# A change to a kernel

A Trainium2 kernel in raw Bass. Each change is traced through the code before it is run; then its result is given, and at the end why.

## The inputs

The reference program's inputs, by name, type and shape:

~~~text
x: float32 [12500, 128]
src: int32 [200000]
dst: int32 [200000]
edge_attr_4: float32 [200000, 4]
edge_attr_64: float32 [200000, 64]
edge_weight: float32 [200000]
node_vec1: float32 [12500, 1]
L0_gnn_W_self: float32 [128, 128]
L0_gnn_b_self: float32 [128]
L0_gnn_W_neigh: float32 [128, 128]
L0_gnn_b_neigh: float32 [128]
L0_gnn_scale: float32 [256]
L0_gnn_offset: float32 [256]
L1_gnn_W_sc0: float32 [32, 32]
L1_gnn_W_sc1: float32 [32, 32]
L1_gnn_W_l1_0: float32 [32, 32]
L1_gnn_W_l1_1: float32 [32, 32]
L1_gnn_W_fc1: float32 [64, 64]
L1_gnn_W_fc2: float32 [64, 128]
L1_gnn_W_l2_A0: float32 [32, 32]
L1_gnn_W_l2_B0: float32 [32, 32]
L1_gnn_W_l2_C1: float32 [32, 32]
L1_gnn_W_l2_D1: float32 [32, 32]
L1_gnn_W_l3_A: float32 [32, 1]
L1_gnn_W_l3_B: float32 [32, 1]
~~~

## The kernel

This version passes the check below. Parts that the changes do not touch are left out, as marked.

~~~python
import concourse.bass as bass
from concourse import mybir
from contextlib import ExitStack
F32 = mybir.dt.float32
I32 = mybir.dt.int32
ALU = mybir.AluOpType
ACT = mybir.ActivationFunctionType
AX = mybir.AxisListType
P = 128
N = 12500
E = 200000
D = 128
MUL = 32
EF = 64
TH = 4
HE = P * TH
TS = 2 * TH
SG = 2 * HE
NSG = -(-E // SG)
# ... lines 20 to 22 left out
NH = 2 * NSG
IDLE = TWICE // HE * TH
W = 40
NT = max(N + W + 4, -(-N // 512) * 512)
FAR = 1.0e6
NP = P
CB = 4
# ... lines 30 to 40 left out
UN = 4
TR = 4
HC = 2
HB = NP * HC
NHB = -(-N // HB)
HLAST = (N - (NHB - 1) * HB) // HC
def sweep(eng, body, first, last, lo, hi, ring=UN):
# ... lines 48 to 54 left out
def at(s, q, j, back, ring=UN):
    return s - back, q + (j - back) // ring, (j - back) % ring
def settle(eng, mark):
    eng.sem_inc(mark, 1)
def done(eng, signal, step, back=0):
    if not isinstance(step, int) or step >= back:
        eng.wait_ge(signal, step - back + 1)
def uses(eng, signal, rnd, each):
    if not isinstance(rnd, int) or rnd > 0:
        eng.wait_ge(signal, rnd * each)
def refine(dve, v, r0, t, r, steps, m):
    dve.scalar_tensor_tensor(out=t[:, 0, :], in0=r0, scalar=-0.5, in1=v, op0=ALU.mult, op1=ALU.mult).then_inc(steps, 1)
    dve.wait_ge(steps, m * 3 + 1)
    dve.tensor_tensor(t[:, 1, :], t[:, 0, :], r0, ALU.mult).then_inc(steps, 1)
    dve.wait_ge(steps, m * 3 + 2)
    dve.scalar_tensor_tensor(out=r, in0=t[:, 1, :], scalar=1.5, in1=r0, op0=ALU.add, op1=ALU.mult).then_inc(steps, 1)
    dve.wait_ge(steps, m * 3 + 3)
def graph_layers(nc, a, out):
    with ExitStack() as ctx:
        def sb(name, shape, dt=F32):
            return ctx.enter_context(nc.sbuf_tensor(name, shape, dt))
        def sem(name):
            return ctx.enter_context(nc.semaphore(name))
        def bank(name, shape, scope):
            return scope.enter_context(nc.psum_tensor(name, shape, F32))
# ... lines 80 to 89 left out
        base_i = sb("base_i", [1, NH], I32)
        upto = sb("upto", [P, TH, P])
        spare = sb("spare", [P, 2, TH])
        npass_i = sb("npass_i", [1, 1], I32)
        nsum_i = sb("nsum_i", [1, 1], I32)
        iota_f = sb("iota_f", [P, P])
        ident = sb("ident", [P, P])
        ones = sb("ones", [P, P])
        self_wT = sb("self_wT", [P, D])
        neigh_wT = sb("neigh_wT", [P, D])
# ... lines 100 to 106 stand in the diff
        attr_s = sb("attr_s", [NP, NB * CB])
        attr_h = sb("attr_h", [NP, NHB * HC])
        ZPART = NPAD * D // P // ZSPLIT
        assert ZPART * ZSPLIT * P == NPAD * D
        early = ctx.enter_context(ExitStack())
        offs = early.enter_context(nc.sbuf_tensor("offs_s", [P, D], F32))
        zeros = early.enter_context(nc.sbuf_tensor("zeros", [P, ZPART], F32))
        dst0 = early.enter_context(nc.sbuf_tensor("dst0", [P, NH, TH], F32))
# ... lines 115 to 122 stand in the diff
        e64_p = early.enter_context(nc.sbuf_tensor("e64_first", [P, NPRE, TS, EF], F32))
        first_ld = [sem(f"first_groups_ld{i}") for i in range(NPRE)]
        with ExitStack() as s0:
            def tmp(name, shape, dt=F32):
                return s0.enter_context(nc.sbuf_tensor(name, shape, dt))
# ... lines 128 to 147 left out
            ps_w = bank("ps_w", [P, 2, D], s0)
# ... lines 149 to 162 left out
            with nc.Block() as block:
                @block.sync
                def _(sp):
# ... lines 166 to 170 left out
                    for g in range(NPRE):
# ... lines 172 to 174 left out
                        sp.dma_start(srow_p[:, g, :],
                                     a["src"][of_g].rearrange("(o e) -> o e", o=1).to_broadcast([P, SG])).then_inc(first_ld[g], 16)
# ... lines 177 to 192 left out
                    sp.dma_start(attr_r[NB - 1:NB, 0:PLAST, :].rearrange("b p c -> b (p c)"),
                                 a["node_vec1"][(NB - 1) * BN:N].rearrange("(b n) o -> b (n o)", b=1)).then_inc(wts_in, 16)
                    sp.dma_start(attr_rh[0:NHB - 1, :, :].rearrange("b p c -> b (p c)"),
                                 a["node_vec1"][0:(NHB - 1) * HB].rearrange("(b n) o -> b (n o)", b=NHB - 1)).then_inc(wts_in, 16)
                    sp.dma_start(attr_rh[NHB - 1:NHB, 0:HLAST, :].rearrange("b p c -> b (p c)"),
                                 a["node_vec1"][(NHB - 1) * HB:N].rearrange("(b n) o -> b (n o)", b=1)).then_inc(wts_in, 16)
# ... lines 199 to 208 left out
                def _(pool):
# ... lines 210 to 216 left out
                    pool.memset(ident[:, :], 0.0).then_inc(idn, 1)
# ... lines 218 to 224 left out
                def _(dve):
                    step = 0
                    def link(ins):
                        nonlocal step
                        step += 1
                        ins.then_inc(step0, 1)
                        dve.wait_ge(step0, step)
# ... lines 232 to 247 left out
                    dve.tensor_tensor(diag[:, :, :], ident[0:98, None, 0:98].to_broadcast([98, 4, 98]),
                                      ext[:, 0, :, None].to_broadcast([98, 4, 98]), ALU.mult).then_inc(diag_d, 1)
                    dve.tensor_reduce(span1[:, :], span[:, :], AX.X, ALU.max).then_inc(span_d, 1)
# ... lines 251 to 294 left out
                def _(pe):
# ... lines 296 to 305 left out
                    pe.transpose(ps_s[:, :], span1[:, :], ident[0:98, 0:98]).then_inc(span_t, 1)
# ... lines 307 to 329 left out
        def live_sg(s):
            return not isinstance(s, int) or 0 <= s < NSG
        def live_self(b):
            return not isinstance(b, int) or 0 <= b < NHB
        assert NHB * UN == NSG
        with ExitStack() as s2:
            def tmp(name, shape, dt=F32):
                return s2.enter_context(nc.sbuf_tensor(name, shape, dt))
            def sem(name):
                return s2.enter_context(nc.semaphore(name))
# ... lines 340 to 345 left out
            hot = tmp("hot0", [P, 2, TS, W])
# ... lines 347 to 386 left out
            w_in, w_scaled = sem("late_w_in"), sem("late_w_scaled")
            s_keep = sem("self_keep")
            s_tr, s_xT, s_mm, s_relu = sem("self_tr"), sem("self_xT"), sem("self_mm"), sem("self_relu")
            s_stat, s_var, s_cen, s_hn, s_add, s_sd = (sem("self_stat"), sem("self_var"), sem("self_cen"), sem("self_hn"),
                                                       sem("self_add"), sem("self_sd"))
# ... lines 392 to 397 stand in the diff
                return q if j < NPRE else q + 1
            assert IDLE == TH
            npass = nc.values_load(npass_i[0:1, 0:1], min_val=1, max_val=N // W + 1)
            with nc.Fori(0, npass):
                with nc.Block() as block:
                    @block.sync
                    def _(sp):
                        def loads(s, q, j):
                            b0 = sp.value_load(near_i[0:1, bass.ds(s * 2, 1)], min_val=0, max_val=N - W)
                            b1 = sp.value_load(near_i[0:1, bass.ds(s * 2 + 1, 1)], min_val=0, max_val=N - W)
# ... lines 408 to 412 left out
                            if not is_first(s):
                                sp.dma_start(src_s[:, j, :].rearrange("p (h k) -> p h k", h=2),
                                             edges_of(a["src"], e0, False)).then_inc(ld[j], 16)
                                sp.dma_start(srow_s[:, j, :],
                                             a["src"][bass.ds(e0, SG)].rearrange("(o e) -> o e", o=1).to_broadcast([P, SG])).then_inc(ld[j], 16)
                                sp.dma_start(ew_s[:, j, :].rearrange("p (h k) -> p h k", h=2),
                                             edges_of(a["edge_weight"], e0, False)).then_inc(ld[j], 16)
                            sp.dma_start(xw_s[:, j, 0, :], a["x"][bass.ds(b0, W), :]).then_inc(xw_ld[j], 16)
                            sp.dma_start(xw_s[:, j, 1, :], a["x"][bass.ds(b1, W), :]).then_inc(xw_ld[j], 16)
# ... lines 422 to 429 left out
                        def late_weights():
                            n = 0
                            def put(to, fro):
                                nonlocal n
                                sp.dma_start(to, fro).then_inc(w_in, 16)
                                n += 16
                            for r in range(2):
                                put(fc2_w[EF * r:EF * (r + 1), D * r:D * (r + 1)], a["L1_gnn_W_fc2"])
# ... lines 438 to 453 stand in the diff
                            if live_sg(s):
                                loads(s, q, j)
                                if j == 2:
                                    done(sp, s_xT, q, 1)
# ... lines 458 to 460 left out
                            if j == 3 and live_self(q - 2):
# ... lines 462 to 470 left out
                        for i in range(UN):
                            sp.wait_ge(hid_st[i], 16 * len(range(i, NSG, UN)))
                        sp.wait_ge(res_st, 16 * NHB)
                    @block.vector
                    def _(dve):
                        def self_statistics(b):
# ... lines 477 to 486 left out
                            dve.tensor_scalar(var[:, :], mv[:, :, 1], 1e-9, None, ALU.add).then_inc(s_var, 1)
                        def self_result(b):
# ... lines 489 to 497 left out
                            dve.tensor_tensor(hn[:, :, :], hn[:, :, :], vecs[0:NP, 0, None, :].to_broadcast([NP, HC, D]),
                                              ALU.mult).then_inc(s_hn, 1)
                            done(dve, s_hn, b)
                            done(dve, s_keep, b)
                            dve.tensor_tensor(hn[:, :, :], hn[:, :, :], x_keep[:, :, :], ALU.add).then_inc(s_add, 1)
                            done(dve, s_add, b)
                            uses(dve, res_st, b, 16)
# ... lines 505 to 525 stand in the diff
                                edge_part(s, q, j)
                            else:
                                hidden(s, q, j)
                            if isinstance(s, int) and s == NSG - 1:
                                late_weights()
                            if j == 1 and live_self(q - 1):
                                self_statistics(q - 1)
                            if j == 2 and live_self(q - 1):
                                self_result(q - 1)
                        def hidden(s, q, j):
                            m, r, i = at(s, q, j, 1)
                            if live_sg(m):
                                done(dve, e_sig, m)
                                uses(dve, hid_st[i], r, 16)
                                dve.scalar_tensor_tensor(out=hid[:, i, :, :], in0=sig[:, i % 2, :, :], scalar=1.679,
                                                         in1=ps_h[:, :, :], op0=ALU.mult, op1=ALU.mult).then_inc(e_hid, 1)
                        def edge_part(s, q, j):
# ... lines 543 to 562 left out
                            for t in range(TS):
                                hf, i = t // TH, t % TH
# ... lines 565 to 580 left out
                            dve.scalar_tensor_tensor(out=away[:, 1, :], in0=upon[:, :], scalar=1.0, in1=away[:, 0, :],
                                                     op0=ALU.is_gt, op1=ALU.mult).then_inc(n_away2, 1)
                            done(dve, n_away2, s)
                            done(dve, n_scat, s, 3)
                            dve.tensor_tensor(to_i[:, j, :], away[:, 1, :], srcf[:, :], ALU.add).then_inc(n_to, 1)
                        dve.tensor_copy(ps_upto[:, :, :], upto[:, :, :]).then_inc(n_upto, 1)
                        sweep(dve, body, 0, NSG + 3, 8, 192)
                        dve.tensor_scalar(base[:, :], base[:, :], float(W), None, ALU.add).then_inc(n_bases, 1)
# ... lines 589 to 591 left out
                        dve.tensor_scalar(near0[:, :], base[:, :], float(N - W), None, ALU.min).then_inc(n_bases, 1)
                        dve.wait_ge(n_bases, 3)
                        dve.scalar_tensor_tensor(out=dst0[:, :, :], in0=past[:, :, :], scalar=FAR, in1=dst0[:, :, :],
                                                 op0=ALU.mult, op1=ALU.add).then_inc(n_bases, 1)
# ... lines 596 to 651 left out
                    def _(act):
                        def body(s, q, j):
                            m, r, i = at(s, q, j, 1)
                            if live_sg(m):
# ... lines 656 to 659 left out
                                act.copy(vals[:, i, TH:TS, :], ps_v[1][:, :, :]).then_inc(n_vals, 1)
                            if live_sg(s):
# ... lines 662 to 664 left out
                                act.copy(eT[:, k, :, :], ps_t[:, :, :]).then_inc(e_eT, 1)
# ... lines 666 to 668 left out
                                act.copy(near[:, k, TH:TS, :], ps_n[1][:, :, :]).then_inc(n_near, 1)
# ... lines 670 to 672 left out
                            if j == 3 and live_self(q):
                                uses(act, x_ld, q + 1, 16)
                                done(act, s_add, q, 1)
                                act.copy(x_keep[:, :, :], x_in[:, :, :]).then_inc(s_keep, 1)
                                done(act, s_tr, q)
                                done(act, s_mm, q, 1)
                                act.copy(xT[:, :, :], ps_self[:, 0, :, 0:NP]).then_inc(s_xT, 1)
# ... lines 680 to 689 left out
                    def _(pool):
                        def body(s, q, j):
                            done(pool, n_to, s)
                            done(pool, n_vals, s)
                            for hf in range(2):
                                if hf == 0 and isinstance(s, int) and s == NSG - 1:
                                    continue
                                if isinstance(s, int) and s == 0:
                                    pool.wait_ge(z_st[hf], 16 * ZSPLIT)
                                else:
                                    pool.wait_ge(added[hf], s * TH * 16)
                                settle(pool, n_scat if hf == 1 else passed)
                                for t in range(hf * TH, (hf + 1) * TH):
                                    pool.indirect_dma_start(
                                        out=sums_d[hf], out_offset=bass.IndirectOffsetOnAxis(ap=to_i[:, j, t:t + 1], axis=0),
                                        in_=vals[:, j, t, :], in_offset=None, compute_op=ALU.add).then_inc(added[hf], 16)
                        sweep(pool, body, 0, NSG, 4, 192)
                        pool.wait_ge(added[0], 16 * TH * (NSG - 1))
                        pool.wait_ge(added[1], 16 * TH * NSG)
                        pool.dma_reset(range(min(x.num for x in added), max(x.num for x in added) + 1))
                nums = sorted(x.num for x in sems0)
# ... lines 711 to 718 stand in the diff
        e4_ld = [sem(f"e_e4_ld{i}") for i in range(UN)]
        hid_ld = [sem(f"e_hid_ld{i}") for i in range(UN)]
# ... lines 721 to 731 stand in the diff
            def tmp(name, shape, dt=F32):
                return s3.enter_context(nc.sbuf_tensor(name, shape, dt))
            b_in = tmp("b_in", [NP, UN, CB, D])
            t_in = tmp("t_in", [NP, TR, NTAB, CB, D])
# ... lines 736 to 767 left out
            with nc.Block() as block:
# ... lines 769 to 782 left out
                def _(pool):
                    pool.memset(blank[:, :], 0.0).then_inc(m_blank, 1)
                    def body(b, q, j):
                        m, r, i = at(b, q, j, 0, TR)
                        r, i = quad(r, i)
                        if live(m):
                            done(pool, m_cen, m)
                            done(pool, m_x1, m, 2)
                            pool.tensor_tensor(y[:, i % 2, :, :], h[:, i % 2, :, :],
                                               vecs[0:NP, 1, None, :].to_broadcast([NP, CB, D]), ALU.mult).then_inc(m_hs, 1)
                            done(pool, m_hs, m)
                            uses(pool, b_ld[i], r + 1, 16)
                            pool.tensor_tensor(y[:, i % 2, :, :], y[:, i % 2, :, :], b_in[:, i, :, :], ALU.add).then_inc(m_y, 1)
# ... lines 796 to 835 left out
                def _(act):
# ... lines 837 to 843 left out
                    def body(b, q, j):
                        if live(b):
                            act.copy(clear[:, bass.ds(b * (2 * NT // NB), 2 * NT // NB)], blank[:, :]).then_inc(cleared, 1)
                            done(act, m_sum, b)
                            done(act, m_mm, b, 2)
                            act.copy(nT[:, j % 2, :, :], ps_n[:, :, 0:NP]).then_inc(m_nT, 1)
# ... lines 850 to 857 left out
                        if live(m):
                            done(act, m_tr, m)
                            done(act, m_f, m, 2)
                            act.copy(x1T[:, i % 2, :, :], ps_t[:, :, 0:NP]).then_inc(m_x1T, 1)
# ... lines 862 to 867 left out
                        if live(m):
                            done(act, m_f, m)
                            uses(act, pk_st[i], r, 32)
                            for c in range(CB):
                                act.activation(pack[:, i, c, 1, :], ps_f[i % 2][:, c, 0:D], ACT.Copy,
                                               scale=attr_s[:, bass.ds(m * CB + c, 1)])
                                last = act.activation(f_sb[:, i, c, :], ps_f[i % 2][:, c, D:2 * D], ACT.Copy,
                                                      scale=attr_s[:, bass.ds(m * CB + c, 1)])
# ... lines 876 to 880 left out
                def _(dve):
                    def statistics(m, rows, which, eps):
# ... lines 883 to 892 left out
                        dve.tensor_scalar(var[:, which, :], mv[:, which, :, 1], eps, None, ALU.add).then_inc(m_var[which], 1)
# ... lines 894 to 918 left out
        with ExitStack() as s4:
            def tmp(name, shape, dt=F32):
                return s4.enter_context(nc.sbuf_tensor(name, shape, dt))
            src_s = tmp("src_e", [P, UN, TS], I32)
            e4_s = tmp("e4_s", [P, UN, TS, 4])
            hid = tmp("hid_e", [P, UN, TS // 2, P])
# ... lines 925 to 943 stand in the diff
            o_sb = tmp("o_sb", [NP, HC, D])
            th = tmp("th", [NP, HC])
            k2 = tmp("k2", [NP, HC])
            over = tmp("over", [NP, HC])
# ... lines 948 to 966 left out
            with nc.Block() as block:
                @block.vector
                def _(dve):
                    dve.tensor_copy(base[:, :], base0[:, :])
                    dve.tensor_copy(base_i[:, :], base0[0:1, :]).then_inc(clear_d, 1)
                    dve.wait_ge(clear_d, 1)
                    dve.wait_ge(cleared, NB)
            npass = nc.values_load(nsum_i[0:1, 0:1], min_val=1, max_val=N // W + 2)
            with nc.Fori(0, npass):
                with nc.Block() as block:
                    @block.sync
                    def _(sp):
                        def body(s, q, j):
                            e0 = first_edge(sp, s)
# ... lines 981 to 987 stand in the diff
                            sp.dma_start(e4_s[:, j, :, :].rearrange("p (h k) e -> p h (k e)", h=2),
                                         edges_of(a["edge_attr_4"], e0, True)).then_inc(e4_ld[j], 16)
                        sweep(sp, body, 0, NSG, 4, 192)
                    @block.gpsimd
                    def _(pool):
                        def body(s, q, j):
                            uses(pool, src_ld[j], q + 1, 16)
                            done(pool, e_prod, s, UN)
                            settle(pool, passed)
                            for t in range(idle_tiles(s), TS):
                                pool.indirect_dma_start(
                                    out=fg[:, j, t, :], out_offset=None, in_=f_d,
                                    in_offset=bass.IndirectOffsetOnAxis(ap=src_s[:, j, t:t + 1], axis=0)).then_inc(gath[j], 16)
                        sweep(pool, body, 0, NSG, 4, 192)
                        for i in range(UN):
                            pool.wait_ge(gath[i], 16 * (TS * len(range(i, NSG, UN)) - (IDLE if i == (NSG - 1) % UN else 0)))
                        pool.dma_reset(range(min(x.num for x in gath), max(x.num for x in gath) + 1))
                    @block.tensor
                    def _(pe):
                        def body(s, q, j):
                            if live_sg(s):
                                k = j % 2
                                uses(pe, hid_ld[j], q + 1, 16)
                                done(pe, e_prod, s, 2)
                                for t in range(TS // 2):
                                    last = pe.matmul(ps_w[k][:, 2 * t:2 * t + 2, :, :], hid[:, j, t, :], fc2_w[:, :],
                                                     start=True, stop=True)
                                last.then_inc(e_fc2, 1)
# ... lines 1016 to 1051 stand in the diff
                        def body(s, q, j):
# ... lines 1053 to 1072 stand in the diff
                                uses(act, g_out, hb, 16)
                                for c in range(HC):
                                    last = act.activation(o_sb[:, c, :], y[:, c, :], ACT.Identity,
                                                          bias=nb[:, c:c + 1], scale=rs[:, c:c + 1])
                                last.then_inc(g_o, 1)
                            if j == 0 and live_self(q - 3):
                                done(act, g_arg, q - 3)
                                done(act, g_t, q - 3, 1)
                                act.activation(trig[:, :, :], r1[:, :, :], ACT.Sin).then_inc(g_trig, 1)
                            if j == 1 and live_self(q - 4):
                                hb = q - 4
                                done(act, g_o, hb)
                                act.dma_start(half_rows(out, hb, half_used(hb)),
                                              o_sb[0:half_used(hb), :, :].rearrange("p c d -> p (c d)")).then_inc(g_out, 16)
                            if j == 2 and live_self(q - 2):
                                done(act, g_t, q - 2, 1)
                                act.dma_start(xs_in[:, :, :, :].rearrange("p c g d -> p (c g d)"),
                                              half_rows(xs_d, q - 2, NP)).then_inc(g_xs, 16)
                            if j == 2 and live_self(q - 3):
                                done(act, g_var, q - 3)
                                done(act, g_rs, q - 3, 1)
                                act.activation(sd[:, :], var[:, :], ACT.Sqrt).then_inc(g_sd, 1)
                        sweep(act, body, 0, END, FIRST, 192)
# ... lines 1096 to 1114 stand in the diff
                            for n, part in enumerate(TWO_PI):
                                link(4 + n, dve.scalar_tensor_tensor(out=th[:, :], in0=k2[:, :], scalar=-part, in1=th[:, :],
                                                                     op0=ALU.mult, op1=ALU.add))
                            link(7, dve.tensor_scalar(r1[:, 0, :], th[:, :], PI, -PI, ALU.min, ALU.max))
                            link(8, dve.tensor_scalar(th[:, :], th[:, :], 1.5707963267948966, None, ALU.add))
                            link(9, dve.tensor_scalar(over[:, :], th[:, :], PI, -6.283185307179586, ALU.is_gt, ALU.mult))
                            link(10, dve.tensor_tensor(th[:, :], th[:, :], over[:, :], ALU.add))
                            link(11, dve.tensor_scalar(r1[:, 1, :], th[:, :], PI, -PI, ALU.min, ALU.max))
                            settle(dve, g_arg)
                        def combined(hb):
                            done(dve, g_trig, hb)
                            dve.tensor_tensor(sin_a[:, :], trig[:, 0, :], attr_h[:, bass.ds(hb * HC, HC)], ALU.mult).then_inc(g_sin, 1)
                            dve.wait_ge(g_sin, hb * 2 + 1)
                            dve.tensor_scalar(sin_a[:, :], sin_a[:, :], 1.0 / 32.0, None, ALU.mult).then_inc(g_sin, 1)
                            uses(dve, g_xs, hb + 1, 16)
                            for c in range(HC):
                                last = dve.scalar_tensor_tensor(out=t_sb[:, c, :], in0=xs_in[:, c, 1, :],
                                                                scalar=trig[:, 1, c:c + 1], in1=xs_in[:, c, 0, :],
                                                                op0=ALU.mult, op1=ALU.add)
                            last.then_inc(g_t, 1)
                            done(dve, g_t, hb)
                            dve.wait_ge(g_sin, hb * 2 + 2)
# ... lines 1137 to 1143 stand in the diff
                            done(dve, g_y, hb)
                            for c in range(HC):
                                last = dve.bn_stats(st6[:, c, :], y[:, c, :])
                            last.then_inc(g_st, 1)
                            dve.wait_ge(g_st, hb * 2 + 1)
# ... lines 1149 to 1152 left out
                            dve.wait_ge(g_st, hb * 2 + 2)
                            done(dve, g_sd, hb, 1)
                            dve.tensor_scalar(var[:, :], mv[:, :, 1], 1e-5, None, ALU.add).then_inc(g_var, 1)
                        def normalised(hb):
                            done(dve, g_sd, hb)
                            dve.reciprocal(r0[:, :], sd[:, :]).then_inc(g_rs, 1)
                            done(dve, g_rs, hb)
                            refine(dve, var[:, :], r0[:, :], nw, rs[:, :], g_nw, hb)
                            dve.scalar_tensor_tensor(out=nb[:, :], in0=mv[:, :, 0], scalar=-1.0,
                                                     in1=rs[:, :], op0=ALU.mult, op1=ALU.mult).then_inc(g_nb, 1)
                        def body(s, q, j):
                            if live_sg(s):
                                k = j % 2
                                done(dve, e_raw, s, 1)
                                dve.tensor_tensor(rel[:, :, :], dstf[:, bass.ds(s * 2, 2), :],
                                                  base[:, bass.ds(s * 2, 2), None].to_broadcast([P, 2, TH]),
# ... lines 1169 to 1204 stand in the diff
                                dve.tensor_copy(staged[:, :, :], table[:, :, bass.ds((q - 2) * HB, HB)]).then_inc(g_stage, 1)
                            if j == 3 and live_self(q - 2):
                                angle(q - 2)
                            if j == 1 and live_self(q - 3):
# ... lines 1209 to 1214 stand in the diff
                        dve.tensor_scalar(base_i[:, :], base[0:1, :], float(N), None, ALU.min).then_inc(e_bases, 1)
                        dve.wait_ge(e_bases, 2)
                nums = sorted(x.num for x in sems1)
                assert nums == list(range(nums[0], nums[0] + len(nums)))
                nc.all_engine_barrier(sems_to_clear=range(nums[0], nums[0] + len(nums)))
_INS = ["x", "src", "dst", "edge_attr_4", "edge_attr_64", "edge_weight", "node_vec1", "L0_gnn_W_self", "L0_gnn_b_self",
        "L0_gnn_W_neigh", "L0_gnn_b_neigh", "L0_gnn_scale", "L0_gnn_offset", "L1_gnn_W_sc0", "L1_gnn_W_sc1",
        "L1_gnn_W_l1_0", "L1_gnn_W_l1_1", "L1_gnn_W_fc1", "L1_gnn_W_fc2", "L1_gnn_W_l2_A0", "L1_gnn_W_l2_B0",
# ... lines 1223 to 1236 left out
~~~

## The check

Each version is built for the chip and then run in the instruction-level simulator with its race detector on. The run must end, and the outputs must be finite and agree with the reference within bounds. A version can fail by a data race, a semaphore race, a deadlock, NaN or inf, wrong values, a read of memory that it has not written, or a refusal by the build. The simulator fills memory that was never written with NaN and refuses most reads of bytes that still belong to an earlier tile. The race detector takes semaphore waits and drains, with what follows from them, as order. Queue order serves between TensorE's matmuls and transposes, except in the row-tile case below; on another engine it does not order a compute instruction's write after an earlier compute instruction's read, whatever the distance. It also counts as data races, when nothing orders them, two engines on one PSUM bank and 32-partition quadrant, reads included; two matmuls from different row tiles of one tiling mode into one bank and quadrant; and two Pool instructions in which different Q7 cores both read or both write the same 16 partitions, the cores being counted from each operand's start partition. A wait on an engine's compute instruction covers its earlier compute instructions. Most reads of SBUF or PSUM bytes last written under another tensor's name are refused, padding included.

## Change 1, to the kernel above

~~~diff
--- before.py
+++ after.py
@@ -100,7 +100,7 @@
         node_w = sb("node_w", [P, 2 * D])
         fc1_w = sb("fc1_w", [P, 2 * EF])
         fc2_w = sb("fc2_w", [P, 2 * D])
-        lin_w = sb("lin_w", [P, 5, D])
+        lin_w = sb("lin_w", [P, 2, D + 1])
         bias4 = sb("bias4", [1, 2, CB, D])
         vecs = sb("vecs", [P, 4, D])
         attr = sb("attr", [NP, NB * CB])
@@ -115,8 +115,7 @@
         near0 = early.enter_context(nc.sbuf_tensor("near0", [P, NH], F32))
         near_i = early.enter_context(nc.sbuf_tensor("near_i", [1, NH], I32))
         sc_f = early.enter_context(nc.sbuf_tensor("sc_f", [P, D], F32))
-        lin_f = early.enter_context(nc.sbuf_tensor("lin_f", [P, 4, D], F32))
-        ang_f = early.enter_context(nc.sbuf_tensor("ang_f", [P, 1], F32))
+        lin_f = early.enter_context(nc.sbuf_tensor("lin_f", [P, 2, D + 1], F32))
         src_p = early.enter_context(nc.sbuf_tensor("src_first", [P, NPRE, TS], I32))
         srow_p = early.enter_context(nc.sbuf_tensor("srow_first", [P, NPRE, SG], I32))
         ew_p = early.enter_context(nc.sbuf_tensor("ew_first", [P, NPRE, TS], F32))
@@ -392,6 +391,7 @@
             s_rs, s_nw, s_res = sem("self_rs"), sem("self_nw"), sem("self_res")
             sems0 = [w_in, w_scaled, x_ld, res_st, s_tr, s_xT, s_mm, s_relu, s_stat, s_var, s_keep, s_cen, s_hn, s_add, s_sd, s_rs, s_nw, s_res] + ld + xw_ld + added + e64_ld + hid_st + [e_tr, e_eT, e_fc1, e_sig, e_hid] + [n_srcf, n_rel, n_hot, n_same, n_upto, n_away, n_away2, n_to, n_psn, n_near,
                                           n_psv, n_vals, n_scat, n_bases]
+            LATE = 20
             def is_first(s):
                 return isinstance(s, int) and s < NPRE
             def loads_so_far(q, j):
@@ -438,16 +438,16 @@
                             put(node_w[0:MUL, D:D + MUL], a["L1_gnn_W_l1_0"])
                             put(sc_f[0:MUL, 0:MUL], a["L1_gnn_W_sc0"])
                             put(lin_f[0:MUL, 0, 0:MUL], a["L1_gnn_W_l2_A0"])
-                            put(ang_f[0:MUL, 0:1], a["L1_gnn_W_l3_A"])
+                            put(lin_f[0:MUL, 0, D:D + 1], a["L1_gnn_W_l3_A"])
+                            put(lin_f[3 * MUL:D, 1, 0:MUL], a["L1_gnn_W_l2_B0"])
+                            put(lin_f[3 * MUL:D, 1, D:D + 1], a["L1_gnn_W_l3_B"])
                             for d in range(3):
                                 c = MUL * (d + 1)
                                 put(node_w[MUL + d:D:3, D + c:D + c + MUL], a["L1_gnn_W_l1_1"])
                                 put(sc_f[MUL + d:D:3, c:c + MUL], a["L1_gnn_W_sc1"])
                                 put(lin_f[c:c + MUL, 0, c:c + MUL], a["L1_gnn_W_l2_D1"])
-                                put(lin_f[0:MUL, d + 1, c:c + MUL], a["L1_gnn_W_l2_C1"])
-                                put(lin_f[c:c + MUL, d + 1, 0:MUL], a["L1_gnn_W_l2_B0"])
-                                put(ang_f[c:c + MUL, 0:1], a["L1_gnn_W_l3_B"])
-                            assert n == 16 * 24
+                                put(lin_f[c - MUL:c, 1, c:c + MUL], a["L1_gnn_W_l2_C1"])
+                            assert n == 16 * LATE
                         def body(s, q, j):
                             if isinstance(s, int) and s == NSG - UN:
                                 late_weights()
@@ -505,21 +505,16 @@
                             dve.tensor_tensor(res[:, :, :], hn[:, :, :], offs[:, None, :].to_broadcast([NP, HC, D]),
                                               ALU.add).then_inc(s_res, 1)
                         def late_weights():
-                            dve.wait_ge(w_in, 16 * 24)
-                            for d in range(3):
-                                c = MUL * (d + 1)
-                                dve.tensor_scalar(lin_f[c:c + MUL, d + 1, 0:MUL], lin_f[c:c + MUL, d + 1, 0:MUL],
-                                                  3.0 ** -0.5, None, ALU.mult)
-                                dve.tensor_scalar(ang_f[c:c + MUL, 0:1], ang_f[c:c + MUL, 0:1],
-                                                  3.0 ** -0.5, None, ALU.mult)
+                            dve.wait_ge(w_in, 16 * LATE)
+                            dve.tensor_scalar(lin_f[3 * MUL:D, 1, :], lin_f[3 * MUL:D, 1, :], 3.0 ** -0.5, None, ALU.mult)
                             dve.tensor_scalar(fc2_w[:, :], fc2_w[:, :], 1.0 / 8.0, None, ALU.mult).then_inc(w_scaled, 1)
                             dve.wait_ge(w_scaled, 1)
                             dve.tensor_copy(node_w[:, 0:MUL], sc_f[:, 0:MUL])
                             dve.tensor_copy(node_w[:, MUL:D].rearrange("p (w d) -> p d w", d=3),
                                             sc_f[:, MUL:D].rearrange("p (d w) -> p d w", d=3))
-                            dve.tensor_copy(lin_w[:, 4, :], ang_f[:, 0:1].to_broadcast([P, D]))
-                            dve.tensor_copy(lin_w[:, 0:4, 0:MUL], lin_f[:, :, 0:MUL])
-                            dve.tensor_copy(lin_w[:, 0:4, MUL:D].rearrange("p k (w d) -> p k d w", d=3),
+                            dve.tensor_copy(lin_w[:, :, 0:MUL], lin_f[:, :, 0:MUL])
+                            dve.tensor_copy(lin_w[:, :, D:D + 1], lin_f[:, :, D:D + 1])
+                            dve.tensor_copy(lin_w[:, :, MUL:D].rearrange("p k (w d) -> p k d w", d=3),
                                             lin_f[:, :, MUL:D].rearrange("p k (d w) -> p k d w", d=3))
                         def body(s, q, j):
                             if live_sg(s):
@@ -711,8 +706,7 @@
                 assert nums == list(range(nums[0], nums[0] + len(nums)))
                 nc.all_engine_barrier(sems_to_clear=range(nums[0], nums[0] + len(nums)))
         early.close()
-        g_stage, g_tr, g_lin, g_th, g_arg, g_trig = (sem("g_stage"), sem("g_tr"), sem("g_lin"), sem("g_th"), sem("g_arg"),
-                                                     sem("g_trig"))
+        g_stage, g_tr, g_th, g_arg, g_trig = sem("g_stage"), sem("g_tr"), sem("g_th"), sem("g_arg"), sem("g_trig")
         g_xs, g_sin, g_t, g_y, g_st, g_var = sem("g_xs"), sem("g_sin"), sem("g_t"), sem("g_y"), sem("g_st"), sem("g_var")
         g_sd, g_rs, g_nw, g_nb, g_o, g_out = sem("g_sd"), sem("g_rs"), sem("g_nw"), sem("g_nb"), sem("g_o"), sem("g_out")
         src_ld = [sem(f"e_src_ld{i}") for i in range(UN)]
@@ -721,11 +715,12 @@
         gath = [sem(f"e_gath{i}") for i in range(UN)]
         e_fc2 = sem("e_fc2")
         e_rel, e_raw, e_hot, e_prod = sem("e_rel"), sem("e_raw"), sem("e_hot"), sem("e_prod")
-        e_seg, e_sums, e_lin, e_add1, e_add = sem("e_seg"), sem("e_sums"), sem("e_lin"), sem("e_add1"), sem("e_add")
+        e_vec, e_dir, e_dot, e_attr, e_iota = sem("e_vec"), sem("e_dir"), sem("e_dot"), sem("e_attr"), sem("e_iota")
+        e_seg, e_add1, e_add = sem("e_seg"), sem("e_add1"), sem("e_add")
         e_bases, clear_d = sem("e_bases"), sem("e_clear")
         sems1 = src_ld + e4_ld + hid_ld + gath + [e_fc2, e_rel, e_raw, e_hot, e_prod,
-                                                  e_seg, e_sums, e_lin, e_add1, e_add, e_bases,
-                                                  g_stage, g_tr, g_lin, g_th, g_arg, g_trig, g_xs, g_sin, g_t, g_y,
+                                                  e_vec, e_dir, e_dot, e_attr, e_iota, e_seg, e_add1, e_add, e_bases,
+                                                  g_stage, g_tr, g_th, g_arg, g_trig, g_xs, g_sin, g_t, g_y,
                                                   g_st, g_var, g_sd, g_rs, g_nw, g_nb, g_o, g_out]
         table = sb("table", [P, 2, NT])
         with ExitStack() as s3:
@@ -925,19 +920,17 @@
             fg = tmp("fg", [P, UN, TS, D])
             rel = tmp("rel1", [P, 2, TH])
             raw = tmp("raw", [P, 2, TS, W])
-            hot = tmp("hot1", [P, 2, TS, 4, W])
+            hot = tmp("hot1", [P, 2, TS, W])
+            vec = tmp("vec", [P, TS, 3, MUL])
+            spread = tmp("spread", [P, TS, 4, MUL])
             prod = tmp("prod", [P, 2, TS, 2, D])
-            sums = tmp("sums", [P, 2, 2, 4, W])
-            sums_a = tmp("sums_a", [P, 2, 2, W])
             ps_w = [bank(f"ps_ew{i}", [P, TS, 4, MUL], s4) for i in range(2)]
-            ps_u = [bank(f"ps_eu{i}", [P, 2, 4, W], s4) for i in range(2)]
-            ps_cb = [bank(f"ps_ec{i}", [P, 512], s4) for i in range(2)]
-            ps_c = [ps_cb[i][:, 0:4 * W].rearrange("p (g h w) -> p g h w", g=2, h=2) for i in range(2)]
-            ps_lin = ps_cb[0][:, 4 * W:4 * W + HB].rearrange("p (c d) -> p c d", c=HC)
-            ps_ang = ps_cb[0][:, 4 * W + HB:4 * W + HB + HC]
-            assert HB == HC * D
+            ps_u = [bank(f"ps_eu{i}", [P, 2, 2, W], s4) for i in range(2)]
+            ps_lin = bank("ps_lin", [NP, HC, D + 1], s4)
+            ps_fix = bank("ps_fix", [P, 2, TS * 4 + W], s4)
+            ps_e4 = ps_fix[:, :, 0:TS * 4].rearrange("p k (t e) -> p k t e", e=4)
+            ps_iota = ps_fix[:, 0, TS * 4:TS * 4 + W]
             staged = tmp("staged", [P, 2, HB])
-            lin = tmp("lin_g", [NP, HC, D])
             xs_in = tmp("xs_in", [NP, HC, 2, D])
             t_sb = tmp("t_sb", [NP, HC, D])
             y = tmp("y_g", [NP, HC, D])
@@ -981,7 +974,7 @@
                             uses(sp, gath[j], q, 16 * TS)
                             settle(sp, passed)
                             done(sp, e_hot, s, UN)
-                            done(sp, e_fc2, s, UN)
+                            done(sp, e_prod, s, UN)
                             sp.dma_start(src_s[:, j, :].rearrange("p (h k) -> p h k", h=2),
                                          edges_of(a["src"], e0, False)).then_inc(src_ld[j], 16)
                             sp.dma_start(hid[:, j, :, :].rearrange("p t e -> p (t e)"), hid_d[bass.ds(s * P, P), :]).then_inc(hid_ld[j], 16)
@@ -1016,36 +1009,24 @@
                             m, r, i = at(s, q, j, 1)
                             if live_sg(m):
                                 k = i % 2
+                                done(pe, e_hot, m)
                                 done(pe, e_prod, m)
-                                done(pe, e_hot, m)
-                                done(pe, e_sums, m, 2)
+                                done(pe, e_add, m, 2)
                                 for t in range(TS):
                                     hf = t // TH
-                                    pe.matmul(ps_u[k][:, hf, 0, :], prod[:, k, t, 0, :], hot[:, k, t, 0, :],
+                                    pe.matmul(ps_u[k][:, hf, 0, :], prod[:, k, t, 0, :], hot[:, k, t, :],
                                               start=(t == 0), stop=False, skip_group_check=True)
-                                    last = pe.matmul(ps_u[k][:, hf, 1:4, :], prod[:, k, t, 1, :], hot[:, k, t, 1:4, :],
+                                    last = pe.matmul(ps_u[k][:, hf, 1, :], prod[:, k, t, 1, :], raw[:, k, t, :],
                                                      start=False, stop=(t == TS - 1), skip_group_check=True)
                                 last.then_inc(e_seg, 1)
-                            m, r, i = at(s, q, j, 2)
                             if j == 2 and live_self(q - 2):
                                 done(pe, g_stage, q - 2)
-                                done(pe, e_add, m if live_sg(m) else NSG + i, 2)
-                                done(pe, g_lin, q - 2, 1)
+                                done(pe, g_y, q - 2, 1)
                                 for c in range(HC):
-                                    pe.transpose(ps_lin[:, c, :], staged[:, 0, c:HB:HC], ident[:, :])
-                                for c in range(HC):
-                                    last = pe.transpose(ps_ang[:, c:c + 1], staged[0:1, 1, c:HB:HC], ident[0:1, 0:1])
+                                    for g in range(2):
+                                        last = pe.matmul(ps_lin[:, c, :], staged[:, g, c:HB:HC], lin_w[:, g, :],
+                                                         start=(g == 0), stop=(g == 1))
                                 last.then_inc(g_tr, 1)
-                            if live_sg(m):
-                                k = i % 2
-                                done(pe, e_sums, m)
-                                done(pe, e_add, m, 2)
-                                if j == 0 and live_self(q - 3):
-                                    done(pe, g_lin, q - 3)
-                                for c in range(4):
-                                    pe.matmul(ps_c[k][:, 0, :, :], lin_w[:, c, :], sums[:, k, :, c, :], start=(c == 0), stop=(c == 3))
-                                last = pe.matmul(ps_c[k][:, 1, :, :], lin_w[:, 4, :], sums_a[:, k, :, :], start=True, stop=True)
-                                last.then_inc(e_lin, 1)
                         sweep(pe, body, 0, END, FIRST, 192)
                     @block.scalar
                     def _(act):
@@ -1053,20 +1034,14 @@
                             if live_sg(s):
                                 k = j % 2
                                 uses(act, e4_ld[j], q + 1, 16)
+                                done(act, e_prod, s, 2)
+                                act.copy(ps_e4[:, k, :, :], e4_s[:, j, :, :]).then_inc(e_attr, 1)
                                 done(act, e_raw, s)
                                 done(act, e_seg, s, 2)
                                 for t in range(TS):
-                                    for c in range(4):
-                                        last = act.activation(hot[:, k, t, c, :], raw[:, k, t, :], ACT.Copy,
-                                                              scale=e4_s[:, j, t, c:c + 1])
+                                    last = act.activation(hot[:, k, t, :], raw[:, k, t, :], ACT.Copy,
+                                                          scale=e4_s[:, j, t, 0:1])
                                 last.then_inc(e_hot, 1)
-                            m, r, i = at(s, q, j, 1)
-                            if live_sg(m):
-                                done(act, e_seg, m)
-                                done(act, e_lin, m, 2)
-                                for c in range(4):
-                                    act.copy(sums_a[MUL * c:MUL * (c + 1), i % 2, :, :], ps_u[i % 2][MUL * c:MUL * (c + 1), :, c, :])
-                                act.copy(sums[:, i % 2, :, :, :], ps_u[i % 2][:, :, :, :]).then_inc(e_sums, 1)
                             if j == 0 and live_self(q - 4):
                                 hb = q - 4
                                 done(act, g_nb, hb)
@@ -1096,19 +1071,14 @@
                         act.wait_ge(g_out, 16 * NHB)
                     @block.vector
                     def _(dve):
-                        def from_sums(hb):
-                            done(dve, g_tr, hb)
-                            done(dve, g_y, hb, 1)
-                            dve.tensor_copy(lin[:, :, :], ps_lin[:, :, :])
-                            done(dve, g_trig, hb, 1)
-                            dve.tensor_scalar(th[:, :], ps_ang[:, :], 0.1, None, ALU.mult).then_inc(g_lin, 1)
                         def angle(hb):
                             def link(i, ins):
                                 ins.then_inc(g_th, 1)
                                 dve.wait_ge(g_th, hb * ANGLE + i)
-                            done(dve, g_lin, hb)
+                            done(dve, g_tr, hb)
+                            done(dve, g_trig, hb, 1)
                             at_h = attr_h[:, bass.ds(hb * HC, HC)]
-                            link(1, dve.scalar_tensor_tensor(out=th[:, :], in0=th[:, :], scalar=1.0 / 32.0, in1=at_h,
+                            link(1, dve.scalar_tensor_tensor(out=th[:, :], in0=ps_lin[:, :, D], scalar=0.1 / 32.0, in1=at_h,
                                                              op0=ALU.mult, op1=ALU.mult))
                             link(2, dve.tensor_scalar(k2[:, :], th[:, :], 0.15915494309189535, ROUND, ALU.mult, ALU.add))
                             link(3, dve.tensor_scalar(k2[:, :], k2[:, :], ROUND, None, ALU.subtract))
@@ -1137,7 +1107,7 @@
                             settle(dve, passed)
                             done(dve, g_o, hb, 1)
                             for c in range(HC):
-                                last = dve.scalar_tensor_tensor(out=y[:, c, :], in0=lin[:, c, :],
+                                last = dve.scalar_tensor_tensor(out=y[:, c, :], in0=ps_lin[:, c, 0:D],
                                                                 scalar=sin_a[:, c:c + 1], in1=t_sb[:, c, :],
                                                                 op0=ALU.mult, op1=ALU.add)
                             last.then_inc(g_y, 1)
@@ -1169,36 +1139,50 @@
                                                   ALU.subtract).then_inc(e_rel, 1)
                                 done(dve, e_rel, s)
                                 done(dve, e_hot, s, 2)
-                                dve.tensor_tensor(raw[:, k, :, :], iota_f[:, None, 0:W].to_broadcast([P, TS, W]),
+                                done(dve, e_seg, s, 2)
+                                dve.tensor_tensor(raw[:, k, :, :], ps_iota[:, None, :].to_broadcast([P, TS, W]),
                                                   rel[:, :, :].rearrange("p h k -> p (h k)")[:, :, None].to_broadcast([P, TS, W]),
                                                   ALU.is_equal).then_inc(e_raw, 1)
-                                done(dve, e_fc2, s)
+                            m, r, i = at(s, q, j, 2)
+                            if live_sg(m):
+                                b0 = dve.value_load(base_i[0:1, bass.ds(m * 2, 1)], min_val=0, max_val=N)
+                                b1 = dve.value_load(base_i[0:1, bass.ds(m * 2 + 1, 1)], min_val=0, max_val=N)
+                                done(dve, e_seg, m)
+                                done(dve, e_add, m, 1)
+                                to = table[:, :, bass.ds(b0, W)]
+                                dve.tensor_tensor(to, ps_u[i % 2][:, 0, :, :], to, ALU.add).then_inc(e_add1, 1)
+                                done(dve, e_add1, m)
+                                to = table[:, :, bass.ds(b1, W)]
+                                dve.tensor_tensor(to, ps_u[i % 2][:, 1, :, :], to, ALU.add).then_inc(e_add, 1)
+                            if live_sg(s):
+                                done(dve, e_attr, s)
                                 if idle_tiles(s):
                                     dve.wait_ge(gath[j], 16 * (TS * (q + 1) - IDLE))
                                 else:
                                     uses(dve, gath[j], q + 1, 16 * TS)
-                                for g in range(2):
-                                    dve.tensor_tensor(prod[:, k, :, g, 0:MUL], ps_w[k][:, :, g, :], fg[:, j, :, 0:MUL], ALU.mult)
-                                    last = dve.tensor_tensor(
-                                        prod[:, k, :, g, MUL:D].rearrange("p t (d u) -> p t d u", d=3),
-                                        ps_w[k][:, :, 2 + g, None, :].to_broadcast([P, TS, 3, MUL]),
-                                        fg[:, j, :, MUL:D].rearrange("p t (d u) -> p t d u", d=3), ALU.mult)
-                                last.then_inc(e_prod, 1)
-                            m, r, i = at(s, q, j, 3)
-                            if live_sg(m):
-                                b0 = dve.value_load(base_i[0:1, bass.ds(m * 2, 1)], min_val=0, max_val=N)
-                                b1 = dve.value_load(base_i[0:1, bass.ds(m * 2 + 1, 1)], min_val=0, max_val=N)
-                                done(dve, e_lin, m)
-                                if j == 3 and live_self(q - 2):
-                                    from_sums(q - 2)
-                                done(dve, e_add, m, 1)
-                                to = table[:, :, bass.ds(b0, W)]
-                                dve.tensor_tensor(to, ps_c[i % 2][:, :, 0, :], to, ALU.add).then_inc(e_add1, 1)
-                                done(dve, e_add1, m)
-                                to = table[:, :, bass.ds(b1, W)]
-                                dve.tensor_tensor(to, ps_c[i % 2][:, :, 1, :], to, ALU.add).then_inc(e_add, 1)
-                            elif j == 3 and live_self(q - 2):
-                                from_sums(q - 2)
+                                attrs = ps_e4[:, k, :, 1:4, None].to_broadcast([P, TS, 3, MUL])
+                                done(dve, e_dot, s, 1)
+                                dve.tensor_tensor(vec[:, :, :, :], fg[:, j, :, MUL:D].rearrange("p t (d u) -> p t d u", d=3),
+                                                  attrs, ALU.mult).then_inc(e_vec, 1)
+                                done(dve, e_prod, s, 1)
+                                dve.tensor_tensor(spread[:, :, 0:3, :],
+                                                  fg[:, j, :, None, 0:MUL].to_broadcast([P, TS, 3, MUL]),
+                                                  attrs, ALU.mult).then_inc(e_dir, 1)
+                                done(dve, e_vec, s)
+                                dve.tensor_reduce(spread[:, :, 3, :], vec[:, :, :, :].rearrange("p t d u -> p t u d"),
+                                                  AX.X, ALU.add).then_inc(e_dot, 1)
+                                done(dve, e_fc2, s)
+                                dve.tensor_tensor(prod[:, k, :, 0, 0:MUL], ps_w[k][:, :, 0, :], fg[:, j, :, 0:MUL], ALU.mult)
+                                dve.tensor_tensor(prod[:, k, :, 0, MUL:D].rearrange("p t (d u) -> p t d u", d=3),
+                                                  ps_w[k][:, :, 2, None, :].to_broadcast([P, TS, 3, MUL]),
+                                                  fg[:, j, :, MUL:D].rearrange("p t (d u) -> p t d u", d=3), ALU.mult)
+                                done(dve, e_dir, s)
+                                dve.tensor_tensor(prod[:, k, :, 1, 0:3 * MUL].rearrange("p t (d u) -> p t d u", d=3),
+                                                  ps_w[k][:, :, 1, None, :].to_broadcast([P, TS, 3, MUL]),
+                                                  spread[:, :, 0:3, :], ALU.mult)
+                                done(dve, e_dot, s)
+                                dve.tensor_tensor(prod[:, k, :, 1, 3 * MUL:D], ps_w[k][:, :, 3, :],
+                                                  spread[:, :, 3, :], ALU.mult).then_inc(e_prod, 1)
                             if j == 0 and live_self(q - 2):
                                 done(dve, e_add, m if live_sg(m) else NSG - 1)
                                 done(dve, g_tr, q - 2, 1)
@@ -1209,6 +1193,8 @@
                                 combined(q - 3)
                             if j == 3 and live_self(q - 3):
                                 normalised(q - 3)
+                        dve.tensor_copy(ps_iota, iota_f[:, 0:W]).then_inc(e_iota, 1)
+                        dve.wait_ge(e_iota, 1)
                         sweep(dve, body, 0, END, FIRST, 192)
                         dve.tensor_scalar(base[:, :], base[:, :], float(W), None, ALU.add).then_inc(e_bases, 1)
                         dve.wait_ge(e_bases, 1)
~~~

### Trace

1. Hunks in order.
- `lin_w` becomes [P, 2, D+1].
- `lin_f` becomes [P, 2, D+1]; `ang_f` goes.
- `LATE = 20`.
- SP `late_weights`: new `put` targets in `lin_f`, 20 DMAs on `w_in`.
- DVE `late_weights`: one scaling of `lin_f[96:128, 1, :]`, three copies into `lin_w`.
- Semaphores: `g_lin`, `e_sums`, `e_lin` go; `e_vec`, `e_dir`, `e_dot`, `e_attr`, `e_iota` come.
- s4 buffers: `hot` smaller, `vec`, `spread` new; PSUM `ps_u`, `ps_lin`, `ps_fix` (views `ps_e4`, `ps_iota`).
- SP: reload of `hid`, `e4_s` waits on `e_prod`.
- PE: segment matmuls use `hot` and `raw`; `ps_lin` is made by matmuls.
- ACT: new copy into `ps_e4`; the `sums` copies go.
- DVE: `from_sums` goes; `angle` and `combined` read `ps_lin`; the body reads `ps_iota`, `ps_e4`, `ps_u`; `ps_iota` is written before the sweep.

2. Count of `put`: 2 (fc2) + 1 + 1 + 4 + 3 × 4 = 20. The old count is 2 + 4 + 3 × 6 = 24. Both agree with their asserts.

3. Are all bytes of `lin_f` written before `tensor_scalar(lin_f[3 * MUL:D, 1, :], ...)`? The puts fill only blocks; rows 96:128, columns 32:128 of slab 1 get no put. Any zero fill stands in lines left out, so its cover of column D cannot be read. The order `w_scaled` wait, then copies, covers the scaling, since a wait covers DVE's earlier instructions.

4. PSUM space. `ps_w[i]`: 8 × 4 × 32 × 4 B = 4096 B, two banks each, four in all. `ps_u[i]`: 2 × 2 × 40 × 4 = 640 B. `ps_lin`: 2 × 129 × 4 = 1032 B. `ps_fix`: 2 × 72 × 4 = 576 B. With a bank each: 4 + 2 + 1 + 1 = 8 banks, the limit. `ps_fix` is one tensor of 576 B: `ps_e4[:, 0]` at bytes 0 to 128, `ps_iota` at 128 to 288, `ps_e4[:, 1]` at 288 to 416. All three lie in one 2 KiB bank and span all 128 partitions, so every quadrant.

5. Operand legality. `raw` reads `ps_iota` (PSUM) and `rel` (SBUF); `vec` and `spread` read `fg` and `attrs` (PSUM); `prod` reads `ps_w` with SBUF; the table add reads `ps_u` with SBUF. Each has one PSUM tensor input, which the Trainium skill, PSUM — Partial Sum Buffer, allows. PSUM writes by ACT and DVE are fp32. The `ps_lin` matmul has 129 columns, under 512.

6. Who touches the `ps_fix` bank?
- ACT, trip s: `uses(act, e4_ld[j], q + 1, 16)`, `done(act, e_prod, s, 2)`, then `act.copy(ps_e4[:, k, :, :], e4_s[:, j, :, :]).then_inc(e_attr, 1)`.
- DVE, once: `tensor_copy(ps_iota, iota_f[:, 0:W])`.
- DVE, trip s: the `raw` op reads `ps_iota`, after waits on `e_raw`, `e_rel`, `e_hot` (back 2), `e_seg` (back 2).
- DVE, trip s: `vec` and `spread` read `ps_e4[:, k]`, after `done(dve, e_attr, s)`.

7. Trip s = 0. Is ACT's copy ordered against DVE's write of `ps_iota` and its first read? For ACT, `done(act, e_prod, 0, 2)` has step 0 < back 2, so it emits nothing; the only wait is `e4_ld[0] >= 16`. `e_iota` is waited on by DVE alone. `done(act, e_raw, s)` stands after the copy. For DVE, the `ps_iota` write has no wait on ACT, and for `raw(0)` the waits on `e_hot` and `e_seg` drop out; `e_attr >= 1` comes only after it. SP's DMA behind `e4_ld[0]` waits on nothing from DVE at s = 0, since the back-UN waits and `uses(sp, gath[j], 0, ...)` drop out. So ACT's write at bytes 0 to 128 and DVE's write and read at bytes 128 to 288 are unordered in both directions. The check counts two engines on one bank and quadrant as a data race, and the Trainium skill, PSUM — Partial Sum Buffer, states that disjoint columns of one bank still collide. This is the first fault.

8. Trip s = 1. ACT's copy into `ps_e4[:, 1]` again has no `e_prod` wait. It follows `e_raw >= 1` from trip 0, so it comes after `raw(0)`. DVE's `vec(0)` and `spread(0)` read `ps_e4[:, 0]` after `e_attr >= 1` only. Nothing orders them against copy 1: a second collision in the same bank.

9. Middle trip s = 100. ACT waits `e_prod >= 99`, that is trip 98 finished. DVE's trip 99 reads of `ps_e4[:, 1]` and `raw(100)` on `ps_iota` (waiting `e_hot >= 99`) stay unordered with copy 100. NSG = 196; at s = 195 the wait is `e_prod >= 194` and trip 194's reads are exposed alike. The double buffering separates addresses and leaves the bank shared.

10. `ps_u[k]`. PE at m waits `done(pe, e_add, m, 2)`, so `e_add >= m - 1` covers both DVE adds of m − 2; DVE waits `done(dve, e_seg, m)`. `start=(t == 0)` clears the bank's bits once; the four column regions are disjoint, so each first write overwrites. Ordered and summed correctly.

11. `raw[:, k]` now has PE as reader. The new `done(dve, e_seg, s, 2)` closes the rewrite. PE's read follows `e_hot >= m + 1`, which follows ACT's `e_raw` wait. The same `e_seg` wait precedes the rewrite of `prod[:, k]`.

12. `vec` and `spread`, single buffers. `done(dve, e_dot, s, 1)` guards `vec`; `done(dve, e_prod, s, 1)` guards both `spread` writes; `e_vec`, `e_dir`, `e_dot` guard the reads. Each increments once per trip.

13. `ps_lin`. For hb = q − 2, PE waits `g_stage >= hb + 1` and `g_y >= hb`, which covers `combined(hb - 1)` and the earlier `angle(hb - 1)`. DVE runs `combined(hb - 1)` at j = 1, PE writes at j = 2, `angle(hb)` reads at j = 3 after `g_tr`. The start for c = 1 clears bits after group c = 0 is complete; data stay. The wait `done(dve, g_trig, hb, 1)` moved from `from_sums` into `angle`. No cycle: PE's waits point to earlier DVE trips.

14. Table staging at j = 0: m = s − 2 = 4q − 2, and the `e_add` wait follows that add in the same body. SP's `e_prod` wait (back UN) covers PE's read of `hid` through `e_fc2`, and ACT's copy of `e4_s` through `e_attr`; `e_hot` covers the scale reads.

15. Weighing. The bank conflict on `ps_fix` holds on every schedule, since no wait joins ACT's copy and DVE's accesses; it arises at trip 0 of the last stage and repeats each trip. The fill of `lin_f` in step 3 would be met earlier but rests on unprinted lines and is not counted. The forecast is a data race between ACT's write of `ps_e4` and DVE's access to `ps_iota`.

Verdict before the run: it fails with a data race (chance of passing: 4 in 100).

### Result

The version failed with a data race.

~~~text
PsumBankConflict: PSUM bank conflict (core 0): Activation WRITE(ps_fix) and the earlier DVE READ(ps_fix) both use PSUM bank 7, partitions 0-31, and nothing orders them: the earlier instruction is DVE instruction #5917 and engine Activation is only synchronized with DVE instructions through #5914.
Prior Instruction I-6763 : DVE TensorTensor wait:S[e_rel]>=1 out=[dt.float32@raw_set:[[640, 128], [1, 320]]] in=[dt.float32@ps_fix_set+32:[[144, 128], [0, 8], [1, 40]], dt.float32@rel1_set:[[8, 128], [1, 8], [0, 40]]] op=AluOpType.is_equal  update:S[e_raw]++1
Current Instruction I-6260 : ACT TensorCopy wait:S[e_e4_ld0]>=16 out=[dt.float32@ps_fix_set:[[144, 128], [1, 32]]] in=[dt.float32@e4_s_set:[[128, 128], [1, 32]]]  update:S[e_attr]++1
~~~

## Trying a fix

Step 7 found this fault. ACT I-6260 writes `ps_e4` at trip 0 after `e_e4_ld0` 16; DVE #5917, I-6763, reads `ps_iota` at float offset 32. Both use bank 7; ACT is synchronised only through DVE #5914. Giving DVE the copy also cures steps 8 and 9.

~~~diff
--- before.py
+++ after.py
@@ -1035,6 +1035,4 @@
                                 k = j % 2
                                 uses(act, e4_ld[j], q + 1, 16)
-                                done(act, e_prod, s, 2)
-                                act.copy(ps_e4[:, k, :, :], e4_s[:, j, :, :]).then_inc(e_attr, 1)
                                 done(act, e_raw, s)
                                 done(act, e_seg, s, 2)
@@ -1156,4 +1154,6 @@
                                 dve.tensor_tensor(to, ps_u[i % 2][:, 1, :, :], to, ALU.add).then_inc(e_add, 1)
                             if live_sg(s):
+                                uses(dve, e4_ld[j], q + 1, 16)
+                                dve.tensor_copy(ps_e4[:, k, :, :], e4_s[:, j, :, :]).then_inc(e_attr, 1)
                                 done(dve, e_attr, s)
                                 if idle_tiles(s):
~~~

Only DVE then touches `ps_fix`. Its trip s - 1 waits on `e_vec` and `e_dir` precede the rewrite of `ps_e4[:, k]`, and `e_attr` orders the new reads. SP refills `e4_s` after `e_hot` and `e_prod`, covering both readers and both waits on `e4_ld[j]`. PSUM space is unchanged. The remaining risk is a second fault in the rebuilt stage, such as wrong values; the recount of its waits found none, so passing is likely. Chance of passing: 84 in 100.

The patched version passed the check.

The run confirms the cure in the simulator: DVE now makes the only printed accesses to `ps_fix`, so no pair of engines is left on its bank; no chip run was made. The `e_vec` and `e_dir` waits of the trip before order the rewrite of `ps_e4[:, k]`. What is given up is ACT's share of the work: the copy now stands in DVE's own stream. The removed `e_prod` wait guarded only that copy.

## Why change 1 failed

The rule is one engine at a time on a PSUM bank and 32-partition quadrant, whatever the bytes. The check states it, and the Trainium skill, PSUM — Partial Sum Buffer, gives it for disjoint columns too. Before the change `raw` read `iota_f` and ACT took its scales from `e4_s`, both in SBUF, so the two engines met on no PSUM bank here.

A chip would be harmed whenever the two accesses overlap: that page gives error status 1004 and mostly wrong data for the reader, while a write that collides only with a read, as in the reported pair, landed intact.

The trace in hindsight. The forecast was right. Steps 4 and 7 decided it: one bank for both views, and no wait on DVE before ACT's first copy. Step 15's "no wait joins ACT's copy and DVE's accesses" is too wide: `e_attr` and `e_prod` order some of the pairs (steps 6 and 9), only not the ones that collide. Step 4 assumed a bank per tensor; bank 7 in the message fits. Step 3 rested on left-out lines; the patched version leaves `lin_f` alone and passed, so that doubt did not trip the check. The collisions of steps 8 and 9 were not reported, since the check stopped at trip 0; the patched version has no ACT copy left to cause them.

To carry over. When a change packs several views or tensors into one PSUM bank, list every engine that touches the same bank and 32-partition quadrant, and check that waits order each cross-engine pair of accesses, including in the first trips, where back-distance waits drop out. Double-buffered slots inside one bank and 32-partition quadrant separate addresses, not engines.
